# A change to a kernel

A Trainium2 kernel in raw Bass. Each change is traced through the code before it is run; then its result is given, and at the end why.

## The inputs

The reference program's inputs, by name, type and shape:

~~~text
x: float32 [128, 512]
src: int32 [4096]
dst: int32 [4096]
edge_attr_4: float32 [4096, 4]
edge_attr_8: float32 [4096, 8]
L0_gnn_ln1_w: float32 [512]
L0_gnn_ln1_b: float32 [512]
L0_gnn_w_in: float32 [1536, 512]
L0_gnn_b_in: float32 [1536]
L0_gnn_w_out: float32 [512, 512]
L0_gnn_b_out: float32 [512]
L0_gnn_ln2_w: float32 [512]
L0_gnn_ln2_b: float32 [512]
L0_gnn_w1: float32 [2048, 512]
L0_gnn_b1: float32 [2048]
L0_gnn_w2: float32 [512, 2048]
L0_gnn_b2: float32 [512]
L1_gnn_W_up0: float32 [128, 128]
L1_gnn_W_up1: float32 [128, 128]
L1_gnn_W_mlp1: float32 [8, 64]
L1_gnn_W_mlp2: float32 [64, 64]
L1_gnn_W_mlp3: float32 [64, 64]
L1_gnn_W_mlp4: float32 [64, 512]
L1_gnn_W_out0: float32 [256, 128]
L1_gnn_W_out1: float32 [256, 128]
L2_gnn_W1: float32 [512, 1024]
L2_gnn_b1: float32 [1024]
L2_gnn_W2: float32 [1024, 512]
L2_gnn_b2: float32 [512]
L2_gnn_eps: float32 [1]
L3_gnn_W1: float32 [512, 64]
L3_gnn_b1: float32 [64]
L3_gnn_W2: float32 [64, 512]
L3_gnn_b2: float32 [512]
~~~

## The kernel

This version passes the check below. Parts that the changes do not touch are left out, as marked.

~~~python
import concourse.bass as bass
from concourse import mybir
from contextlib import ExitStack
N = 128
D = 512
DB = D // 128
E = 4096
EC = E // 128
SB = 4
SBC = EC // SB
HALF = 512
H = 8
DH = D // H
F0 = 4 * D
F0B = F0 // 128
F2 = 2 * D
F2B = F2 // 128
F3 = 64
MUL = 128
RB = 8
HID = 64
EPS = 1e-5
NEG = -1e9
SILU_2MOM = 1.679177
AVG_NEIGH = 10.0
T_SOFT, T_NORM2, T_H1 = 10, 20, 28
WARM = 8
UNROLL = 4
C_BQK, C_BV, C_LN1W, C_LN1B, C_LN2W, C_LN2B = 0, 8, 12, 16, 20, 24
C_B1, C_L2B1, C_EPS, C_Y = 28, 44, 52, 53
C_ALL = C_Y + 4 * EC
def gnn_stack(nc, x_d, cols_d, idx_d, srow_d, feat_d, wm1_d, wm23_d, w4_d, brow_d, b31_d,
              wqk_d, wv_d, wout_d, w1_d, w2_d, wup_d, wo_d, l2w1_d, l2w2_d, l3w1_d, l3w2_d, out_d):
    f32, bf16, f32r, i32 = mybir.dt.float32, mybir.dt.bfloat16, mybir.dt.float32r, mybir.dt.int32
    ALU, ACT, AX = mybir.AluOpType, mybir.ActivationFunctionType, mybir.AxisListType
    ctx = ExitStack()
    with ctx:
        base = (nc.sbuf_base + 63) // 64 * 64
        size = {f32: 4, f32r: 4, i32: 4, bf16: 2}
        def at(name, offset, shape, dt):
            return nc.alloc_sbuf_tensor_at(name, shape, dt, offset=offset)
        cursor = [base]
        def sb(name, shape, dt):
            n = size[dt]
            for s in shape[1:]:
                n *= s
            t = at(name, cursor[0], shape, dt)
            cursor[0] += (n + 63) // 64 * 64
            return t
# ... lines 50 to 67 left out
        l3w1 = sb("l3w1", [128, DB, F3], f32)
        l3w2 = sb("l3w2", [F3 + 1, D], f32)
# ... lines 70 to 80 left out
        ohs = at("ohs", o_w2, [128, EC, 128], bf16)
        ohd = at("ohd", o_w2 + EC * 256, [128, EC, 128], bf16)
# ... lines 83 to 93 left out
        xup_hi = at("xup_hi", o_w2, [128, D], f32r)
        xup_lo = at("xup_lo", o_w2 + 2048, [128, D], f32r)
# ... lines 96 to 99 left out
        assert 16384 + UNROLL * 3072 <= 4 * F0B * D
        warm = sb("warm", [128, D], bf16)
        cols = sb("cols", [128, C_ALL], f32)
        idx_i = sb("idx_i", [128, 2, EC], i32)
        end_f = sb("end_f", [128, 2, EC], f32)
        brow = sb("brow", [128, 3, D], f32)
        b31 = sb("b31", [1, F3], f32)
        ones = sb("ones", [1, 128], f32)
        ident = sb("ident", [128, 128], f32)
        iota_row = sb("iota_row", [128, 128], f32)
        iota_rb = sb("iota_rb", [128, 128], bf16)
        iota_p = sb("iota_p", [128, 1], f32)
        neghalf = sb("neghalf", [128, 1], f32)
        eps1 = sb("eps1", [128, 1], f32)
        mask = sb("mask", [128, 128], f32)
        adj = sb("adj", [128, 128], f32)
        cnt_sd = sb("cnt_sd", [128, 128], f32)
        cnt_ds = sb("cnt_ds", [128, 128], f32)
        xs = sb("xs", [128, D], f32)
        hn = sb("hn", [128, D], f32)
        zn = sb("zn", [128, D], f32)
        xr = sb("xr", [128, D], f32)
        un = sb("un", [128, D], f32)
        hT = sb("hT", [128, DB, 128], f32)
        stats = sb("stats", [128, 6], f32)
        mv = sb("mv", [128, 2], f32)
        ve = sb("ve", [128, 1], f32)
        rstd = sb("rstd", [128, 1], f32)
        vn = sb("vn", [128, D], f32)
        smax = sb("smax", [128, H], f32)
        ssum = sb("ssum", [128, H], f32)
        srec = sb("srec", [128, H], f32)
        oT = sb("oT", [128, DB, 128], f32)
        r3 = sb("r3", [128, F3 + 1], f32)
        zT = sb("zT", [F3 + 1, 128], f32)
        assert cursor[0] <= nc.sbuf_usable_end, (cursor[0], nc.sbuf_usable_end)
        P = [ctx.enter_context(nc.psum_tensor(f"bank{i}", [128, 512], f32)) for i in range(8)]
        def sem(name):
            return ctx.enter_context(nc.semaphore(name))
        in_x, in_cols, in_idx, in_srow, in_feat, in_wm = (sem(f"in_{n}") for n in ("x", "cols", "idx", "srow", "feat", "wm"))
        in_w4, in_brow, in_wqk, in_wv, in_wout = (sem(f"in_{n}") for n in ("w4", "brow", "wqk", "wv", "wout"))
        in_small = sem("in_small")
        in_w1 = [sem(f"in_w1_{j}") for j in range(4)]
        in_w2 = [sem(f"in_w2_{j}") for j in range(4)]
        in_l2w1, in_l2w2, out_sent = sem("in_l2w1"), sem("in_l2w2"), sem("out_sent")
        consts_ready, iota_cast, zeroed, idx_cast = (
            sem(n) for n in ("consts_ready", "iota_cast", "zeroed", "idx_cast"))
        warm_ready = sem("warm_ready")
        var_ready, rstd_ready, dve_chain = sem("var_ready"), sem("rstd_ready"), sem("dve_chain")
        h_ready, hT_ready, hT_act, hT_dve = sem("h_ready"), sem("hT_ready"), sem("hT_act"), sem("hT_dve")
        rad_mm, rad_act, split_ready, w4_split = sem("rad_mm"), sem("rad_act"), sem("split_ready"), sem("w4_split")
        hi_ready, tpw_mm, tpw_act, tpw_dve = sem("hi_ready"), sem("tpw_mm"), sem("tpw_act"), sem("tpw_dve")
        onehots, counts_mm, counts_ready = sem("onehots"), sem("counts_mm"), sem("counts_ready")
        qk_mm, v_mm, qk_ready, v_ready = sem("qk_mm"), sem("v_mm"), sem("qk_ready"), sem("v_ready")
        scores_mm, max_ready, exp_ready, prob_ready = sem("scores_mm"), sem("max_ready"), sem("exp_ready"), sem("prob_ready")
        probT_mm, probT_act, probT_dve = sem("probT_mm"), sem("probT_act"), sem("probT_dve")
        o_mm, o_ready, proj_mm, hb_ready, xr_ready = (
            sem("o_mm"), sem("o_ready"), sem("proj_mm"), sem("hb_ready"), sem("xr_ready"))
        up_mm, up_act, up_dve, down_mm, res_ready = sem("up_mm"), sem("up_act"), sem("up_dve"), sem("down_mm"), sem("res_ready")
# ... lines 159 to 164 left out
        rst_mm, rst_ready, up2_mm, up2_act, up2_dve, down2_mm, hb2_ready = (
            sem(n) for n in ("rst_mm", "rst_ready", "up2_mm", "up2_act", "up2_dve", "down2_mm", "hb2_ready"))
        r3_mm, r3_ready, z3_mm, z3_ready, out_mm, out_ready = (
            sem(n) for n in ("r3_mm", "r3_ready", "z3_mm", "z3_ready", "out_mm", "out_ready"))
        by_dve = (4, 5, 7, 8)
        def taken(c):
            n = sum(1 for k in by_dve if k <= c)
            return (tpw_dve, n) if c in by_dve else (tpw_act, c + 1 - n)
        def y_of(c, m):
            return cols[:, bass.ds(C_Y + 4 * c + m, 1)]
        block = ctx.enter_context(nc.Block())
        @block.sync
        def _(sp):
            sp.dma_start(xs[:, :], x_d).then_inc(in_x, 16)
            sp.dma_start(idx_i[:, :, :], idx_d).then_inc(in_idx, 16)
            sp.dma_start(cols[:, :], cols_d).then_inc(in_cols, 16)
            sp.dma_start(w4[:, :], w4_d).then_inc(in_w4, 16)
            sp.dma_start(wqk[:, :, :], wqk_d).then_inc(in_wqk, 16)
            sp.dma_start(wv[:, :, :], wv_d).then_inc(in_wv, 16)
            sp.dma_start(brow[:, :, :], brow_d.partition_broadcast(128)).then_inc(in_brow, 16)
            sp.dma_start(wout[:, :, :], wout_d).then_inc(in_wout, 16)
            sp.dma_start(wup[:, :, :], wup_d).then_inc(in_small, 16)
            sp.dma_start(wo[:, :, :], wo_d).then_inc(in_small, 16)
            sp.dma_start(l3w1[:, :, :], l3w1_d).then_inc(in_small, 16)
            sp.dma_start(l3w2[:, :], l3w2_d).then_inc(in_small, 16)
            sp.dma_start(b31[:, :], b31_d).then_inc(in_small, 16)
            sp.wait_ge(rad_mm, 12)
            sp.wait_ge(split_ready, 2 * SB)
            for j in range(4):
                sp.dma_start(w1[:, j, :, :], w1_d[:, j, :, :]).then_inc(in_w1[j], 16)
            sp.wait_ge(counts_mm, 2)
            for j in range(4):
                sp.dma_start(w2[:, 4 * j:4 * j + 4, :], w2_d[:, 4 * j:4 * j + 4, :]).then_inc(in_w2[j], 16)
            sp.wait_ge(up_mm, F0B)
            sp.dma_start(src_i[:, :], srow_d.partition_broadcast(128)).then_inc(in_srow, 16)
            sp.wait_ge(down_mm, 1)
            sp.dma_start(l2w1[:, :, :], l2w1_d).then_inc(in_l2w1, 16)
            sp.wait_ge(proj_mm, 1)
            sp.dma_start(l2w2[:, :, :], l2w2_d).then_inc(in_l2w2, 16)
            sp.wait_ge(out_ready, 1)
            sp.dma_start(out_d, un[:, :]).then_inc(out_sent, 16)
            sp.wait_ge(out_sent, 16)
        @block.gpsimd
        def _(pool):
            pool.memset(neghalf[:, :], -0.5).then_inc(consts_ready, 1)
            pool.iota(iota_row[:, :], pattern=[[1, 128]], base=0, channel_multiplier=0,
                      allow_small_or_imprecise_dtypes=True).then_inc(consts_ready, 1)
            pool.iota(iota_p[:, :], pattern=[[1, 1]], base=0, channel_multiplier=1,
                      allow_small_or_imprecise_dtypes=True).then_inc(consts_ready, 1)
            pool.memset(ones[:, :], 1.0).then_inc(consts_ready, 1)
            pool.memset(ident[:, :], 0.0).then_inc(zeroed, 1)
            pool.wait_ge(zeroed, 1)
            pool.affine_select(out=ident[:, :], in_=ident[:, :], compare_op=ALU.not_equal, fill=1.0,
                               base=0, pattern=[[-1, 128]], channel_multiplier=1).then_inc(consts_ready, 1)
            def root(n):
                pool.wait_ge(var_ready, n)
                pool.tensor_tensor(rstd[:, :], ve[:, :], neghalf[:, :], ALU.pow).then_inc(rstd_ready, 1)
            pool.wait_ge(consts_ready, 5)
            root(1)
            root(2)
            pool.wait_ge(h_ready, 1)
            pool.wait_ge(in_brow, 16)
            pool.tensor_tensor(un[:, :], hn[:, :], brow[:, 0, :], ALU.add).then_inc(hb_ready, 1)
            pool.tensor_tensor(xs[:, :], xs[:, :], brow[:, 1, :], ALU.add).then_inc(hb_ready, 1)
            root(3)
            pool.wait_ge(xr_ready, 1)
            pool.wait_ge(hb_ready, 2)
            pool.tensor_tensor(xs[:, :], xs[:, :], xr[:, :], ALU.add).then_inc(hb_ready, 1)
            root(4)
            pool.wait_ge(up_mm, F0B)
            pool.wait_ge(in_srow, 16)
            pool.wait_ge(idx_cast, 1)
            for c in range(EC):
                b = c % UNROLL
                if c >= UNROLL:
                    pool.wait_ge(gathered, c - UNROLL + 1)
                pool.tensor_scalar(gsel[b][:, :], src_i[:, c * 128:(c + 1) * 128], iota_p[:, :], None,
                                   ALU.is_equal).then_inc(gsel_ready, 1)
                if c >= UNROLL:
                    pool.wait_ge(scattered, c - UNROLL + 1)
                pool.tensor_scalar(oh[b][:, :], iota_row[:, :], end_f[:, 1, c:c + 1], None,
                                   ALU.is_equal).then_inc(oh_ready, 1)
            root(5)
            pool.wait_ge(h_ready, 5)
            pool.tensor_tensor(un[:, :], hn[:, :], brow[:, 2, :], ALU.add).then_inc(hb2_ready, 1)
            pool.wait_ge(hb2_ready, 1)
            pool.tensor_tensor(xs[:, :], xs[:, :], un[:, :], ALU.add).then_inc(hb2_ready, 1)
            root(6)
        @block.scalar
        def _(act):
            act.dma_start(feat[:, :, :], feat_d).then_inc(in_feat, 16)
            act.dma_start(wm1[:, :], wm1_d).then_inc(in_wm, 16)
            act.dma_start(wm23[:, :, :], wm23_d).then_inc(in_wm, 16)
            act.preload_act_table(ACT.Silu)
            def radial(layer):
                for s in range(SB):
                    act.wait_ge(rad_mm, SB * layer + s + 1)
                    scale = RB ** -0.5 if layer == 0 else SILU_2MOM * HID ** -0.5
                    act.activation(hid[layer % 2][:, s, :], P[4 + s][:, :], ACT.Silu,
                                   scale=scale).then_inc(rad_act, 1)
            def tpw_out(cs):
                for c in cs:
                    if c not in by_dve:
                        act.wait_ge(tpw_mm, c + 1)
                        act.activation(tpw[:, c, :], P[4 + c % 4][:, :], ACT.Copy,
                                       scale=SILU_2MOM * HID ** -0.5).then_inc(tpw_act, 1)
            def xn_out(w, b):
                for j in (2, 3):
                    act.activation(hT[:, j, :], P[1][:, (j - 2) * 128:(j - 1) * 128], ACT.Identity,
                                   scale=cols[:, w + j:w + j + 1],
                                   bias=cols[:, b + j:b + j + 1]).then_inc(hT_act, 1)
            radial(0)
            radial(1)
            act.wait_ge(in_cols, 16)
            act.wait_ge(hT_ready, 1)
            xn_out(C_LN1W, C_LN1B)
            radial(2)
            act.wait_ge(rad_act, 3 * SB)
            for s in range(SB):
                act.activation(stk[s][0:64, 0, :], hid[0][0:64, s, :], ACT.Copy).then_inc(hi_ready, 1)
                act.activation(stk[s][64:128, 1, :], hid[0][64:128, s, :], ACT.Copy).then_inc(hi_ready, 1)
            act.wait_ge(v_mm, 1)
            act.activation(vn[:, :], P[0][:, :], ACT.Copy).then_inc(v_ready, 1)
# ... lines 288 to 308 left out
            act.wait_ge(hT_ready, 3)
            act.activation(hT[:, 2:4, :], P[1][:, 0:256], ACT.Copy).then_inc(hT_act, 1)
            tpw_out(range(T_H1, EC))
            def weigh(c, k, first):
                act.wait_ge(oh_ready, c + 1)
                if not first:
                    act.wait_ge(scattered, c - UNROLL + 1)
                for m in range(4):
                    last = act.activation(ysel[k][:, m, :], oh[k][:, :], ACT.Copy, scale=y_of(c, m))
                last.then_inc(ysel_ready, 1)
            for k in range(UNROLL):
                weigh(k, k, True)
            with act.Fori(1, EC // UNROLL) as i:
                for k in range(UNROLL):
                    weigh(i * UNROLL + k, k, False)
            act.wait_ge(scattered, EC)
            act.activation(msg[:, 4:7, :], P[7][:, 0:384], ACT.Copy).then_inc(msg_act, 1)
            act.activation(msg[:, 7, :], P[7][:, 384:512], ACT.Copy, scale=3.0 ** -0.5).then_inc(msg_act, 1)
# ... lines 327 to 332 left out
            act.wait_ge(hT_ready, 4)
            act.activation(hT[:, 2:4, :], P[1][:, 0:256], ACT.Copy).then_inc(hT_act, 1)
        @block.vector
        def _(dve):
            chained = [0]
            def link(ins):
                chained[0] += 1
                ins.then_inc(dve_chain, 1)
                dve.wait_ge(dve_chain, chained[0])
            def stat(src):
                link(dve.bn_stats(stats[:, :], src))
                link(dve.bn_aggr(mv[:, :], stats[:, :]))
                dve.tensor_scalar(ve[:, :], mv[:, 1:2], EPS, None, ALU.add).then_inc(var_ready, 1)
            def relu_norm(n):
                stat(xs[:, :])
                link(dve.tensor_scalar(hn[:, :], xs[:, :], mv[:, 0:1], 0.0, ALU.subtract, ALU.max))
                dve.wait_ge(rstd_ready, n)
                ins = dve.tensor_scalar(hn[:, :], hn[:, :], rstd[:, :], None, ALU.mult)
                ins.then_inc(h_ready, 1)
            def affine_norm(src, n):
                stat(src)
                dve.wait_ge(rstd_ready, n)
                dve.tensor_scalar(zn[:, :], src, mv[:, 0:1], rstd[:, :], ALU.subtract, ALU.mult)\
                   .then_inc(h_ready, 1)
            def tpw_out(*cs):
                for c in cs:
                    assert c in by_dve
                    dve.wait_ge(tpw_mm, c + 1)
                    dve.tensor_scalar(tpw[:, c, :], P[4 + c % 4][:, :], SILU_2MOM * HID ** -0.5, None,
                                      ALU.mult).then_inc(tpw_dve, 1)
            dve.memset(warm[:, :], 0.0).then_inc(warm_ready, 1)
            dve.wait_ge(in_x, 16)
            relu_norm(1)
            dve.wait_ge(h_ready, 1)
            affine_norm(hn[:, :], 2)
            dve.wait_ge(consts_ready, 5)
            link(dve.tensor_copy(iota_rb[:, :], iota_row[:, :]))
            dve.wait_ge(in_idx, 16)
            dve.tensor_copy(end_f[:, :, :], idx_i[:, :, :]).then_inc(idx_cast, 1)
            dve.wait_ge(idx_cast, 1)
            def onehot(k, t, cs):
                for c in cs:
                    dve.tensor_scalar(t[:, c, :], iota_rb[:, :], end_f[:, k, c:c + 1], None,
                                      ALU.is_equal).then_inc(onehots, 1)
            onehot(0, ohs, range(4))
            dve.wait_ge(in_cols, 16)
            dve.wait_ge(hT_ready, 1)
            for j in (0, 1):
                dve.tensor_scalar(hT[:, j, :], P[0][:, j * 128:(j + 1) * 128],
                                  cols[:, C_LN1W + j:C_LN1W + j + 1], cols[:, C_LN1B + j:C_LN1B + j + 1],
                                  ALU.mult, ALU.add).then_inc(hT_dve, 1)
            dve.wait_ge(in_w4, 16)
            link(dve.tensor_copy(w4hi[:, :], w4[:, :]))
            dve.tensor_tensor(w4lo[:, :], w4[:, :], w4hi[:, :], ALU.subtract).then_inc(w4_split, 1)
            onehot(0, ohs, range(4, EC))
            onehot(1, ohd, range(EC))
            for s in range(SB):
                h = hid[0][:, s, :]
                dve.wait_ge(hi_ready, 2 * s + 1)
                dve.tensor_tensor(stk[s][64:128, 0, :], h[0:64, :], stk[s][0:64, 0, :],
                                  ALU.subtract).then_inc(split_ready, 1)
                dve.wait_ge(hi_ready, 2 * s + 2)
                dve.tensor_tensor(stk[s][0:64, 1, :], h[64:128, :], stk[s][64:128, 1, :],
                                  ALU.subtract).then_inc(split_ready, 1)
            for g in range(2):
                dve.wait_ge(qk_mm, g + 1)
                dve.tensor_tensor(qkT[:, 4 * g:4 * g + 4, :],
                                  P[2 + g][:, :].rearrange("p (b n) -> p b n", b=4),
                                  cols[:, C_BQK + 4 * g:C_BQK + 4 * g + 4].unsqueeze(2).broadcast_to([128, 4, 128]),
                                  ALU.add).then_inc(qk_ready, 1)
            dve.wait_ge(counts_mm, 2)
            link(dve.tensor_tensor(adj[:, :], P[1][:, 0:128], ident[:, :], ALU.add))
            dve.tensor_scalar(eps1[:, :], cols[:, C_EPS:C_EPS + 1], 1.0, None, ALU.add).then_inc(dve_chain, 1)
            link(dve.tensor_scalar(mask[:, :], adj[:, :], 0.5, NEG, ALU.is_lt, ALU.mult))
            chained[0] += 1
            dve.wait_ge(dve_chain, chained[0])
            dve.scalar_tensor_tensor(out=cnt_sd[:, :], in0=ident[:, :], scalar=eps1[:, :], in1=P[1][:, 0:128],
                                     op0=ALU.mult, op1=ALU.add).then_inc(counts_ready, 1)
            dve.tensor_tensor(cnt_ds[:, :], P[1][:, 128:256], ident[:, :], ALU.add).then_inc(counts_ready, 1)
            for g in range(2):
                dve.wait_ge(scores_mm, g + 1)
# ... lines 414 to 419 left out
                dve.tensor_scalar(smax[:, 4 * g:4 * g + 4], smax[:, 4 * g:4 * g + 4], -1.0, None,
                                  ALU.mult).then_inc(max_ready, 1)
            tpw_out(4, 5)
            for g in range(2):
                dve.wait_ge(exp_ready, 4 * g + 4)
                link(dve.reciprocal(srec[:, 4 * g:4 * g + 4], ssum[:, 4 * g:4 * g + 4]))
                for b in range(4):
                    s = 4 * g + b
                    dve.tensor_scalar(prob[:, s, :], prob[:, s, :], srec[:, s:s + 1], None,
                                      ALU.mult).then_inc(prob_ready, 1)
                if g == 0:
                    tpw_out(7, 8)
# ... lines 432 to 434 left out
            dve.tensor_tensor(oT[:, :, :], P[2][:, :].rearrange("p (b n) -> p b n", b=4),
                              cols[:, C_BV:C_BV + 4].unsqueeze(2).broadcast_to([128, 4, 128]),
                              ALU.add).then_inc(o_ready, 1)
            dve.wait_ge(proj_mm, 1)
            dve.wait_ge(hb_ready, 1)
            dve.tensor_tensor(xr[:, :], P[3][:, :], un[:, :], ALU.add).then_inc(xr_ready, 1)
            dve.wait_ge(xr_ready, 1)
            affine_norm(xr[:, :], 3)
            dve.wait_ge(hT_ready, 2)
            for j in (0, 1):
                dve.tensor_scalar(hT[:, j, :], P[0][:, j * 128:(j + 1) * 128],
                                  cols[:, C_LN2W + j:C_LN2W + j + 1], cols[:, C_LN2B + j:C_LN2B + j + 1],
                                  ALU.mult, ALU.add).then_inc(hT_dve, 1)
            for j in range(0, F0B, 2):
                dve.wait_ge(up_mm, j + 1)
                dve.tensor_scalar(hid0T[:, j, :], P[j % 3][:, 0:128], cols[:, C_B1 + j:C_B1 + j + 1], 0.0,
                                  ALU.add, ALU.max).then_inc(up_dve, 1)
            dve.wait_ge(down_mm, 1)
            dve.wait_ge(hb_ready, 3)
            dve.tensor_tensor(xs[:, :], P[3][:, :], xs[:, :], ALU.add).then_inc(res_ready, 1)
            dve.wait_ge(res_ready, 1)
            relu_norm(4)
            dve.wait_ge(hT_ready, 3)
            dve.tensor_copy(hT[:, 0:2, :], P[0][:, 0:256].rearrange("p (b n) -> p b n", b=2)).then_inc(hT_dve, 1)
            dve.wait_ge(lift_mm, 1)
            link(dve.tensor_scalar(xup_hi[:, :], P[2][:, :], MUL ** -0.5, None, ALU.mult))
            dve.scalar_tensor_tensor(out=xup_lo[:, :], in0=P[2][:, :], scalar=MUL ** -0.5, in1=xup_hi[:, :],
                                     op0=ALU.mult, op1=ALU.subtract).then_inc(lift_ready, 1)
            def messages(c, k, first):
                b = k % 2
                g, p, t = P[k], prod[k], tdot[b]
                w = tpw[:, bass.ds(c, 1), :].rearrange("p a (q u) -> p (a q) u", q=4)
                dve.wait_ge(gathered, c + 1)
                if not first:
                    dve.wait_ge(scattered, c - UNROLL + 1)
                dve.tensor_scalar(t[:, :], g[:, 128:256], y_of(c, 1), None, ALU.mult).then_inc(t_steps, 1)
                dve.tensor_tensor(p[:, 0:5:4, :], g[:, 0:128].unsqueeze(1).broadcast_to([128, 2, 128]),
                                  w[:, 0:2, :], ALU.mult)
                dve.wait_ge(t_steps, 3 * c + 1)
                dve.scalar_tensor_tensor(out=t[:, :], in0=g[:, 256:384], scalar=y_of(c, 2), in1=t[:, :],
                                         op0=ALU.mult, op1=ALU.add).then_inc(t_steps, 1)
                dve.wait_ge(t_steps, 3 * c + 2)
                dve.scalar_tensor_tensor(out=t[:, :], in0=g[:, 384:512], scalar=y_of(c, 3), in1=t[:, :],
                                         op0=ALU.mult, op1=ALU.add).then_inc(t_steps, 1)
                dve.tensor_tensor(p[:, 1:4, :], g[:, 128:512].rearrange("p (m u) -> p m u", m=3),
                                  w[:, 2:3, :].broadcast_to([128, 3, 128]), ALU.mult)
                dve.wait_ge(t_steps, 3 * c + 3)
                dve.tensor_tensor(p[:, 5, :], t[:, :], w[:, 3, :], ALU.mult).then_inc(prod_ready, 1)
            for k in range(UNROLL):
                messages(k, k, True)
            with dve.Fori(1, EC // UNROLL) as i:
                for k in range(UNROLL):
                    messages(i * UNROLL + k, k, False)
            dve.wait_ge(scattered, EC)
            dve.tensor_copy(msg[:, 0:4, :], P[6][:, :].rearrange("p (b n) -> p b n", b=4)).then_inc(msg_dve, 1)
            dve.wait_ge(msgT_mm, 1)
# ... lines 491 to 493 left out
            dve.scalar_tensor_tensor(out=xs[:, 0:128], in0=P[4][:, 0:128], scalar=final, in1=xs[:, 0:128],
                                     op0=ALU.mult, op1=ALU.add).then_inc(l1_done, 1)
            xv = xs[:, 128:512].rearrange("p (v m) -> p m v", m=3)
            dve.scalar_tensor_tensor(out=xv, in0=P[4][:, 128:512].rearrange("p (m v) -> p m v", m=3),
                                     scalar=final, in1=xv, op0=ALU.mult, op1=ALU.add).then_inc(l1_done, 1)
            dve.wait_ge(l1_done, 2)
            relu_norm(5)
            dve.wait_ge(rst_mm, 1)
            dve.tensor_copy(hT[:, :, :], P[0][:, :].rearrange("p (b n) -> p b n", b=4)).then_inc(rst_ready, 1)
            for j in range(0, F2B, 2):
                dve.wait_ge(up2_mm, j + 1)
                dve.tensor_scalar(hid2T[:, j, :], P[(1, 2, 4, 5)[j % 4]][:, 0:128], cols[:, C_L2B1 + j:C_L2B1 + j + 1], 0.0,
                                  ALU.add, ALU.max).then_inc(up2_dve, 1)
            dve.wait_ge(down2_mm, 1)
            dve.wait_ge(hb2_ready, 2)
            dve.tensor_tensor(xs[:, :], P[3][:, :], xs[:, :], ALU.add).then_inc(res_ready, 1)
            dve.wait_ge(res_ready, 2)
            relu_norm(6)
            dve.memset(r3[:, F3:F3 + 1], 1.0).then_inc(r3_ready, 1)
            dve.wait_ge(hT_ready, 4)
            dve.tensor_copy(hT[:, 0:2, :], P[0][:, 0:256].rearrange("p (b n) -> p b n", b=2)).then_inc(hT_dve, 1)
            dve.wait_ge(r3_mm, 1)
            dve.tensor_scalar(r3[:, 0:F3], P[2][:, 0:F3], 0.0, None, ALU.max).then_inc(r3_ready, 1)
            dve.wait_ge(z3_mm, 1)
            dve.tensor_copy(zT[:, :], P[4][0:F3 + 1, 0:128]).then_inc(z3_ready, 1)
            dve.wait_ge(out_mm, 1)
            dve.tensor_tensor(un[:, :], P[5][:, :], xs[:, :], ALU.add).then_inc(out_ready, 1)
        @block.tensor
        def _(pe):
            def transposes(src, n, dsts, signal):
                for j in range(n):
                    last = pe.transpose(dsts[j], src[j], ident[:, :])
                last.then_inc(signal, 1)
            def radial(layer):
                for s in range(SB):
                    if layer == 0:
                        pe.matmul(P[4 + s][:, :], wm1[:, :], feat[:, s, :], start=True, stop=True).then_inc(rad_mm, 1)
                    else:
                        pe.wait_ge(rad_act, SB * (layer - 1) + s + 1)
                        pe.matmul(P[4 + s][:, :], wm23[:, layer - 1, :], hid[(layer - 1) % 2][:, s, :],
                                  start=True, stop=True).then_inc(rad_mm, 1)
            def paths(cs):
                for c in cs:
                    s, half, col = c // SBC, c % SBC // 4, c % 4 * 128
                    if c >= 4:
                        pe.wait_ge(*taken(c - 4))
                    h = stk[s][:, half, col:col + 128]
                    pe.matmul(P[4 + c % 4][:, :], h, w4hi[:, :], start=True, stop=False)
                    pe.matmul(P[4 + c % 4][:, :], h, w4lo[:, :], start=False, stop=True).then_inc(tpw_mm, 1)
            def blocks(src):
                return [src[:, j * 128:(j + 1) * 128] for j in range(4)]
            two_banks = [P[j // 2][:, (j % 2) * 128:(j % 2 + 1) * 128] for j in range(4)]
            pe.wait_ge(warm_ready, 1)
            for _ in range(WARM):
                pe.matmul(P[0][:, :], warm[:, 0:128], warm[:, :], start=True, stop=True)
            pe.wait_ge(in_feat, 16)
            pe.wait_ge(in_wm, 32)
            radial(0)
            radial(1)
            pe.wait_ge(consts_ready, 5)
            pe.wait_ge(h_ready, 2)
            transposes(blocks(zn), 4, two_banks, hT_ready)
            radial(2)
            pe.wait_ge(in_wqk, 16)
            pe.wait_ge(hT_act, 2)
            pe.wait_ge(hT_dve, 2)
            for b in range(8):
                for j in range(DB):
                    last = pe.matmul(P[2 + b // 4][:, b % 4 * 128:(b % 4 + 1) * 128], wqk[:, j, b * 128:(b + 1) * 128],
                                     hT[:, j, :], start=j == 0, stop=j == DB - 1)
                if b % 4 == 3:
                    last.then_inc(qk_mm, 1)
            pe.wait_ge(in_wv, 16)
            for j in range(DB):
                last = pe.matmul(P[0][:, :], hT[:, j, :], wv[:, j, :], start=j == 0, stop=j == DB - 1)
            last.then_inc(v_mm, 1)
            pe.wait_ge(onehots, 2 * EC)
            for g, (a, b) in enumerate(((ohs, ohd), (ohd, ohs))):
                for c in range(EC):
                    last = pe.matmul(P[1][:, g * 128:(g + 1) * 128], a[:, c, :], b[:, c, :],
                                     start=c == 0, stop=c == EC - 1)
                last.then_inc(counts_mm, 1)
            pe.wait_ge(qk_ready, 2)
# ... lines 577 to 607 left out
            paths(range(T_SOFT, T_NORM2))
            pe.wait_ge(h_ready, 3)
            transposes(blocks(zn), 4, two_banks, hT_ready)
            pe.wait_ge(hT_act, 4)
            pe.wait_ge(hT_dve, 4)
            def down(j):
                if j % 4 == 0:
                    pe.wait_ge(in_w2[j // 4], 16)
                if j % 2:
                    pe.wait_ge(up_act, j // 2 + 1)
                else:
                    pe.wait_ge(up_dve, j // 2 + 1)
                return pe.matmul(P[3][:, :], hid0T[:, j, :], w2[:, j, :], start=j == 0, stop=j == F0B - 1)
# ... lines 621 to 632 left out
            pe.wait_ge(in_small, 80)
            pe.wait_ge(h_ready, 4)
            views = [hn[:, 0:128]] + [hn[:, 128 + m:512:3] for m in range(3)]
            transposes(views, 4, two_banks, hT_ready)
# ... lines 637 to 643 left out
            pe.wait_ge(lift_ready, 1)
            pe.wait_ge(*taken(EC - 1))
            def gather(c, k, first):
                pe.wait_ge(gsel_ready, c + 1)
                if not first:
                    pe.wait_ge(prod_ready, c - UNROLL + 1)
                pe.matmul(P[k][:, :], gsel[k][:, :], xup_hi[:, :], start=True, stop=False)
                pe.matmul(P[k][:, :], gsel[k][:, :], xup_lo[:, :], start=False, stop=True).then_inc(gathered, 1)
            def scatter(c, k, first, last):
                p, y = prod[k], ysel[k]
                pe.wait_ge(ysel_ready, c + 1)
                pe.wait_ge(prod_ready, c + 1)
                pe.matmul(P[6][:, :], y[:, 0, :], p[:, 0:4, :], start=first, stop=last, skip_group_check=True)
                for m in range(3):
                    pe.matmul(P[7][:, m * 128:(m + 1) * 128], y[:, m + 1, :], p[:, 4, :],
                              start=first and m == 0, stop=last, skip_group_check=True)
                pe.matmul(P[7][:, 384:512], oh[k][:, :], p[:, 5, :], start=False, stop=last,
                          skip_group_check=True).then_inc(scattered, 1)
            for k in range(UNROLL):
                gather(k, k, True)
# ... lines 664 to 680 left out
            pe.wait_ge(msgT_act, 1)
            for n, (j, ja) in enumerate(((0, 7), (4, 1), (5, 2), (6, 3))):
                g = 0 if n == 0 else 2
                pe.matmul(P[4][:, n * 128:(n + 1) * 128], msgT[:, j, :], wo[:, g, :], start=True, stop=False)
                last = pe.matmul(P[4][:, n * 128:(n + 1) * 128], msgT[:, ja, :], wo[:, g + 1, :], start=False, stop=True)
            last.then_inc(l1_mm, 1)
            pe.wait_ge(h_ready, 5)
            for j in range(DB):
                last = pe.matmul(P[0][:, j * 128:(j + 1) * 128], hn[:, j * 128:(j + 1) * 128], cnt_sd[:, :],
                                 start=True, stop=True)
            last.then_inc(rst_mm, 1)
            pe.wait_ge(rst_ready, 1)
            pe.wait_ge(in_l2w1, 16)
            pe.wait_ge(in_l2w2, 16)
            pe.wait_ge(l1_done, 2)
            def down2(j):
                if j % 2:
                    pe.wait_ge(up2_act, j // 2 + 1)
                else:
                    pe.wait_ge(up2_dve, j // 2 + 1)
                return pe.matmul(P[3][:, :], hid2T[:, j, :], l2w2[:, j, :], start=j == 0, stop=j == F2B - 1)
# ... lines 702 to 704 left out
                                     start=j == 0, stop=j == DB - 1, skip_group_check=True)
                last.then_inc(up2_mm, 1)
                if f >= 2:
                    down2(f - 2)
            down2(F2B - 2)
            down2(F2B - 1).then_inc(down2_mm, 1)
            pe.wait_ge(h_ready, 6)
            transposes(blocks(hn), 4, two_banks, hT_ready)
            pe.matmul(P[2][:, 0:F3], ones[:, :], b31[:, :], start=True, stop=False)
            pe.wait_ge(hT_dve, 6)
            pe.wait_ge(hT_act, 6)
            for j in range(DB):
                last = pe.matmul(P[2][:, 0:F3], hT[:, j, :], l3w1[:, j, :], start=False, stop=j == DB - 1)
            last.then_inc(r3_mm, 1)
            pe.wait_ge(r3_ready, 2)
            pe.matmul(P[4][0:F3 + 1, 0:128], r3[:, :], cnt_ds[:, :], start=True, stop=True).then_inc(z3_mm, 1)
            pe.wait_ge(z3_ready, 1)
            pe.matmul(P[5][:, :], zT[:, :], l3w2[:, :], start=True, stop=True).then_inc(out_mm, 1)
def kernel(**inputs):
    import numpy as np
    import concourse.bacc as bacc
    from concourse import mybir as _mybir
    from concourse.bass_utils import run_bass_kernel_spmd
    a = {k: np.asarray(v) for k, v in inputs.items()}
    def per_partition(v):
        return v.reshape(-1, 128).T
    def k_major(w):
        return w.reshape(-1, 128, w.shape[1]).transpose(1, 0, 2)
    def twice(w):
        r, c = w.shape
        t = np.zeros((2 * r, 2 * c), w.dtype)
        t[:r, :c] = w
        t[r:, c:] = w
        return t
    b_in = a['L0_gnn_b_in']
    w_in = a['L0_gnn_w_in']
    src, dst = a['src'].astype(np.int32), a['dst'].astype(np.int32)
    y = a['edge_attr_4'].reshape(EC, 128, 4).transpose(1, 0, 2).reshape(128, 4 * EC)
    w2b = np.concatenate([a['L3_gnn_W2'], a['L3_gnn_b2'][None]], 0)
    arrays = {
        'x': a['x'],
        'cols': np.concatenate([per_partition(b_in[:2 * D]), per_partition(b_in[2 * D:]),
                                per_partition(a['L0_gnn_ln1_w']), per_partition(a['L0_gnn_ln1_b']),
                                per_partition(a['L0_gnn_ln2_w']), per_partition(a['L0_gnn_ln2_b']),
                                per_partition(a['L0_gnn_b1']), per_partition(a['L2_gnn_b1']),
                                np.broadcast_to(a['L2_gnn_eps'], (128, 1)), y], 1),
        'idx': np.stack([src.reshape(EC, 128).T, dst.reshape(EC, 128).T], 1),
        'srow': src,
        'feat': a['edge_attr_8'].reshape(SB, 2, HALF, RB).transpose(1, 3, 0, 2).reshape(2 * RB, SB, HALF),
        'wm1': twice(a['L1_gnn_W_mlp1']),
        'wm23': np.stack([twice(a['L1_gnn_W_mlp2']), twice(a['L1_gnn_W_mlp3'])], 1),
        'w4': np.concatenate([a['L1_gnn_W_mlp4']] * 2, 0),
        'brow': np.concatenate([a['L0_gnn_b_out'], a['L0_gnn_b2'], a['L2_gnn_b2']]),
        'b31': a['L3_gnn_b1'][None],
        'wqk': k_major(w_in[:2 * D].T),
        'wv': k_major(w_in[2 * D:].T),
        'wout': k_major(a['L0_gnn_w_out'].T),
        'w1': k_major(a['L0_gnn_w1'].T).reshape(128, DB, 4, 512).transpose(0, 2, 1, 3),
        'w2': k_major(a['L0_gnn_w2'].T),
        'wup': np.stack([a['L1_gnn_W_up0'], a['L1_gnn_W_up1']], 1),
        'wo': np.concatenate([k_major(a['L1_gnn_W_out0']), k_major(a['L1_gnn_W_out1'])], 1),
        'l2w1': k_major(a['L2_gnn_W1']),
        'l2w2': k_major(a['L2_gnn_W2']),
        'l3w1': k_major(a['L3_gnn_W1']),
        'l3w2': w2b,
    }
    arrays = {f"in_{k}": np.ascontiguousarray(v) for k, v in arrays.items()}
    nc = bacc.Bacc("TRN2", target_bir_lowering=False, num_devices=1)
    args = [nc.dram_tensor(k, v.shape, _mybir.dt.from_np(v.dtype), kind="ExternalInput").ap() for k, v in arrays.items()]
    out = nc.dram_tensor("out", (N, D), _mybir.dt.float32, kind="ExternalOutput").ap()
    gnn_stack(nc, *args, out)
    r = run_bass_kernel_spmd(nc, [arrays], core_ids=[0])
    return r.results[0]["out"]
~~~

## The check

Each version is built for the chip and then run in the instruction-level simulator with its race detector on. The run must end, and the outputs must be finite and agree with the reference within bounds. A version can fail by a data race, a semaphore race, a deadlock, NaN or inf, wrong values, a read of memory that it has not written, or a refusal by the build. The simulator fills memory that was never written with NaN and refuses most reads of bytes that still belong to an earlier tile.

## Change 1, to the kernel above

~~~diff
--- before.py
+++ after.py
@@ -23,8 +23,9 @@
 NEG = -1e9
 SILU_2MOM = 1.679177
 AVG_NEIGH = 10.0
-T_SOFT, T_NORM2, T_H1 = 10, 20, 28
-WARM = 8
+T_SOFT, T_NORM2, T_H1 = 12, 22, 29
+POOL_OH = 10
+WARM = 11
 UNROLL = 4
 C_BQK, C_BV, C_LN1W, C_LN1B, C_LN2W, C_LN2B = 0, 8, 12, 16, 20, 24
 C_B1, C_L2B1, C_EPS, C_Y = 28, 44, 52, 53
@@ -103,13 +104,14 @@
         idx_i = sb("idx_i", [128, 2, EC], i32)
         end_f = sb("end_f", [128, 2, EC], f32)
         brow = sb("brow", [128, 3, D], f32)
-        b31 = sb("b31", [1, F3], f32)
-        ones = sb("ones", [1, 128], f32)
+        b31 = sb("b31", [128, F3], f32)
         ident = sb("ident", [128, 128], f32)
         iota_row = sb("iota_row", [128, 128], f32)
         iota_rb = sb("iota_rb", [128, 128], bf16)
         iota_p = sb("iota_p", [128, 1], f32)
         neghalf = sb("neghalf", [128, 1], f32)
+        nscale = sb("nscale", [128, 1], f32)
+        cnt_n = sb("cnt_n", [128, 128], f32)
         eps1 = sb("eps1", [128, 1], f32)
         mask = sb("mask", [128, 128], f32)
         adj = sb("adj", [128, 128], f32)
@@ -149,6 +151,7 @@
         h_ready, hT_ready, hT_act, hT_dve = sem("h_ready"), sem("hT_ready"), sem("hT_act"), sem("hT_dve")
         rad_mm, rad_act, split_ready, w4_split = sem("rad_mm"), sem("rad_act"), sem("split_ready"), sem("w4_split")
         hi_ready, tpw_mm, tpw_act, tpw_dve = sem("hi_ready"), sem("tpw_mm"), sem("tpw_act"), sem("tpw_dve")
+        onehots_pool = sem("onehots_pool")
         onehots, counts_mm, counts_ready = sem("onehots"), sem("counts_mm"), sem("counts_ready")
         qk_mm, v_mm, qk_ready, v_ready = sem("qk_mm"), sem("v_mm"), sem("qk_ready"), sem("v_ready")
         scores_mm, max_ready, exp_ready, prob_ready = sem("scores_mm"), sem("max_ready"), sem("exp_ready"), sem("prob_ready")
@@ -187,7 +190,7 @@
             sp.dma_start(wo[:, :, :], wo_d).then_inc(in_small, 16)
             sp.dma_start(l3w1[:, :, :], l3w1_d).then_inc(in_small, 16)
             sp.dma_start(l3w2[:, :], l3w2_d).then_inc(in_small, 16)
-            sp.dma_start(b31[:, :], b31_d).then_inc(in_small, 16)
+            sp.dma_start(b31[:, :], b31_d.partition_broadcast(128)).then_inc(in_small, 16)
             sp.wait_ge(rad_mm, 12)
             sp.wait_ge(split_ready, 2 * SB)
             for j in range(4):
@@ -201,9 +204,11 @@
             sp.dma_start(l2w1[:, :, :], l2w1_d).then_inc(in_l2w1, 16)
             sp.wait_ge(proj_mm, 1)
             sp.dma_start(l2w2[:, :, :], l2w2_d).then_inc(in_l2w2, 16)
-            sp.wait_ge(out_ready, 1)
-            sp.dma_start(out_d, un[:, :]).then_inc(out_sent, 16)
-            sp.wait_ge(out_sent, 16)
+            for g in range(2):
+                half = slice(g * 256, g * 256 + 256)
+                sp.wait_ge(out_ready, g + 1)
+                sp.dma_start(out_d[:, half], un[:, half]).then_inc(out_sent, 16)
+            sp.wait_ge(out_sent, 32)
         @block.gpsimd
         def _(pool):
             pool.memset(neghalf[:, :], -0.5).then_inc(consts_ready, 1)
@@ -211,7 +216,6 @@
                       allow_small_or_imprecise_dtypes=True).then_inc(consts_ready, 1)
             pool.iota(iota_p[:, :], pattern=[[1, 1]], base=0, channel_multiplier=1,
                       allow_small_or_imprecise_dtypes=True).then_inc(consts_ready, 1)
-            pool.memset(ones[:, :], 1.0).then_inc(consts_ready, 1)
             pool.memset(ident[:, :], 0.0).then_inc(zeroed, 1)
             pool.wait_ge(zeroed, 1)
             pool.affine_select(out=ident[:, :], in_=ident[:, :], compare_op=ALU.not_equal, fill=1.0,
@@ -219,9 +223,13 @@
             def root(n):
                 pool.wait_ge(var_ready, n)
                 pool.tensor_tensor(rstd[:, :], ve[:, :], neghalf[:, :], ALU.pow).then_inc(rstd_ready, 1)
-            pool.wait_ge(consts_ready, 5)
+            pool.wait_ge(consts_ready, 4)
             root(1)
             root(2)
+            pool.wait_ge(idx_cast, 1)
+            for c in range(EC - POOL_OH, EC):
+                pool.tensor_scalar(ohd[:, c, :], iota_row[:, :], end_f[:, 1, c:c + 1], None,
+                                   ALU.is_equal).then_inc(onehots_pool, 1)
             pool.wait_ge(h_ready, 1)
             pool.wait_ge(in_brow, 16)
             pool.tensor_tensor(un[:, :], hn[:, :], brow[:, 0, :], ALU.add).then_inc(hb_ready, 1)
@@ -246,8 +254,10 @@
                                    ALU.is_equal).then_inc(oh_ready, 1)
             root(5)
             pool.wait_ge(h_ready, 5)
-            pool.tensor_tensor(un[:, :], hn[:, :], brow[:, 2, :], ALU.add).then_inc(hb2_ready, 1)
-            pool.wait_ge(hb2_ready, 1)
+            pool.tensor_tensor(xs[:, :], xs[:, :], brow[:, 2, :], ALU.add).then_inc(hb2_ready, 1)
+            pool.wait_ge(rstd_ready, 5)
+            pool.tensor_scalar(un[:, :], hn[:, :], rstd[:, :], None, ALU.mult).then_inc(hb2_ready, 1)
+            pool.wait_ge(hb2_ready, 2)
             pool.tensor_tensor(xs[:, :], xs[:, :], un[:, :], ALU.add).then_inc(hb2_ready, 1)
             root(6)
         @block.scalar
@@ -274,10 +284,10 @@
                                    scale=cols[:, w + j:w + j + 1],
                                    bias=cols[:, b + j:b + j + 1]).then_inc(hT_act, 1)
             radial(0)
-            radial(1)
             act.wait_ge(in_cols, 16)
             act.wait_ge(hT_ready, 1)
             xn_out(C_LN1W, C_LN1B)
+            radial(1)
             radial(2)
             act.wait_ge(rad_act, 3 * SB)
             for s in range(SB):
@@ -349,6 +359,9 @@
                 dve.wait_ge(rstd_ready, n)
                 ins = dve.tensor_scalar(hn[:, :], hn[:, :], rstd[:, :], None, ALU.mult)
                 ins.then_inc(h_ready, 1)
+            def relu_center():
+                stat(xs[:, :])
+                dve.tensor_scalar(hn[:, :], xs[:, :], mv[:, 0:1], 0.0, ALU.subtract, ALU.max).then_inc(h_ready, 1)
             def affine_norm(src, n):
                 stat(src)
                 dve.wait_ge(rstd_ready, n)
@@ -365,7 +378,7 @@
             relu_norm(1)
             dve.wait_ge(h_ready, 1)
             affine_norm(hn[:, :], 2)
-            dve.wait_ge(consts_ready, 5)
+            dve.wait_ge(consts_ready, 4)
             link(dve.tensor_copy(iota_rb[:, :], iota_row[:, :]))
             dve.wait_ge(in_idx, 16)
             dve.tensor_copy(end_f[:, :, :], idx_i[:, :, :]).then_inc(idx_cast, 1)
@@ -374,7 +387,7 @@
                 for c in cs:
                     dve.tensor_scalar(t[:, c, :], iota_rb[:, :], end_f[:, k, c:c + 1], None,
                                       ALU.is_equal).then_inc(onehots, 1)
-            onehot(0, ohs, range(4))
+            onehot(0, ohs, range(12))
             dve.wait_ge(in_cols, 16)
             dve.wait_ge(hT_ready, 1)
             for j in (0, 1):
@@ -384,8 +397,8 @@
             dve.wait_ge(in_w4, 16)
             link(dve.tensor_copy(w4hi[:, :], w4[:, :]))
             dve.tensor_tensor(w4lo[:, :], w4[:, :], w4hi[:, :], ALU.subtract).then_inc(w4_split, 1)
-            onehot(0, ohs, range(4, EC))
-            onehot(1, ohd, range(EC))
+            onehot(0, ohs, range(12, EC))
+            onehot(1, ohd, range(EC - POOL_OH))
             for s in range(SB):
                 h = hid[0][:, s, :]
                 dve.wait_ge(hi_ready, 2 * s + 1)
@@ -453,12 +466,14 @@
             dve.wait_ge(hb_ready, 3)
             dve.tensor_tensor(xs[:, :], P[3][:, :], xs[:, :], ALU.add).then_inc(res_ready, 1)
             dve.wait_ge(res_ready, 1)
-            relu_norm(4)
+            relu_center()
             dve.wait_ge(hT_ready, 3)
             dve.tensor_copy(hT[:, 0:2, :], P[0][:, 0:256].rearrange("p (b n) -> p b n", b=2)).then_inc(hT_dve, 1)
+            dve.wait_ge(rstd_ready, 4)
+            link(dve.tensor_scalar(nscale[:, :], rstd[:, :], MUL ** -0.5, None, ALU.mult))
             dve.wait_ge(lift_mm, 1)
-            link(dve.tensor_scalar(xup_hi[:, :], P[2][:, :], MUL ** -0.5, None, ALU.mult))
-            dve.scalar_tensor_tensor(out=xup_lo[:, :], in0=P[2][:, :], scalar=MUL ** -0.5, in1=xup_hi[:, :],
+            link(dve.tensor_scalar(xup_hi[:, :], P[2][:, :], nscale[:, :], None, ALU.mult))
+            dve.scalar_tensor_tensor(out=xup_lo[:, :], in0=P[2][:, :], scalar=nscale[:, :], in1=xup_hi[:, :],
                                      op0=ALU.mult, op1=ALU.subtract).then_inc(lift_ready, 1)
             def messages(c, k, first):
                 b = k % 2
@@ -497,7 +512,9 @@
             dve.scalar_tensor_tensor(out=xv, in0=P[4][:, 128:512].rearrange("p (m v) -> p m v", m=3),
                                      scalar=final, in1=xv, op0=ALU.mult, op1=ALU.add).then_inc(l1_done, 1)
             dve.wait_ge(l1_done, 2)
-            relu_norm(5)
+            relu_center()
+            dve.wait_ge(rstd_ready, 5)
+            dve.tensor_scalar(cnt_n[:, :], cnt_sd[:, :], rstd[:, :], None, ALU.mult).then_inc(h_ready, 1)
             dve.wait_ge(rst_mm, 1)
             dve.tensor_copy(hT[:, :, :], P[0][:, :].rearrange("p (b n) -> p b n", b=4)).then_inc(rst_ready, 1)
             for j in range(0, F2B, 2):
@@ -505,19 +522,24 @@
                 dve.tensor_scalar(hid2T[:, j, :], P[(1, 2, 4, 5)[j % 4]][:, 0:128], cols[:, C_L2B1 + j:C_L2B1 + j + 1], 0.0,
                                   ALU.add, ALU.max).then_inc(up2_dve, 1)
             dve.wait_ge(down2_mm, 1)
-            dve.wait_ge(hb2_ready, 2)
+            dve.wait_ge(hb2_ready, 3)
             dve.tensor_tensor(xs[:, :], P[3][:, :], xs[:, :], ALU.add).then_inc(res_ready, 1)
             dve.wait_ge(res_ready, 2)
-            relu_norm(6)
+            relu_center()
             dve.memset(r3[:, F3:F3 + 1], 1.0).then_inc(r3_ready, 1)
             dve.wait_ge(hT_ready, 4)
             dve.tensor_copy(hT[:, 0:2, :], P[0][:, 0:256].rearrange("p (b n) -> p b n", b=2)).then_inc(hT_dve, 1)
+            dve.wait_ge(rstd_ready, 6)
             dve.wait_ge(r3_mm, 1)
-            dve.tensor_scalar(r3[:, 0:F3], P[2][:, 0:F3], 0.0, None, ALU.max).then_inc(r3_ready, 1)
+            link(dve.scalar_tensor_tensor(out=r3[:, 0:F3], in0=P[2][:, 0:F3], scalar=rstd[:, :], in1=b31[:, :],
+                                          op0=ALU.mult, op1=ALU.add))
+            dve.tensor_scalar(r3[:, 0:F3], r3[:, 0:F3], 0.0, None, ALU.max).then_inc(r3_ready, 1)
             dve.wait_ge(z3_mm, 1)
             dve.tensor_copy(zT[:, :], P[4][0:F3 + 1, 0:128]).then_inc(z3_ready, 1)
-            dve.wait_ge(out_mm, 1)
-            dve.tensor_tensor(un[:, :], P[5][:, :], xs[:, :], ALU.add).then_inc(out_ready, 1)
+            for g in range(2):
+                half = slice(g * 256, g * 256 + 256)
+                dve.wait_ge(out_mm, g + 1)
+                dve.tensor_tensor(un[:, half], P[5 + g][:, 0:256], xs[:, half], ALU.add).then_inc(out_ready, 1)
         @block.tensor
         def _(pe):
             def transposes(src, n, dsts, signal):
@@ -549,10 +571,10 @@
             pe.wait_ge(in_feat, 16)
             pe.wait_ge(in_wm, 32)
             radial(0)
-            radial(1)
-            pe.wait_ge(consts_ready, 5)
+            pe.wait_ge(consts_ready, 4)
             pe.wait_ge(h_ready, 2)
             transposes(blocks(zn), 4, two_banks, hT_ready)
+            radial(1)
             radial(2)
             pe.wait_ge(in_wqk, 16)
             pe.wait_ge(hT_act, 2)
@@ -567,7 +589,8 @@
             for j in range(DB):
                 last = pe.matmul(P[0][:, :], hT[:, j, :], wv[:, j, :], start=j == 0, stop=j == DB - 1)
             last.then_inc(v_mm, 1)
-            pe.wait_ge(onehots, 2 * EC)
+            pe.wait_ge(onehots, 2 * EC - POOL_OH)
+            pe.wait_ge(onehots_pool, POOL_OH)
             for g, (a, b) in enumerate(((ohs, ohd), (ohd, ohs))):
                 for c in range(EC):
                     last = pe.matmul(P[1][:, g * 128:(g + 1) * 128], a[:, c, :], b[:, c, :],
@@ -684,9 +707,9 @@
                 pe.matmul(P[4][:, n * 128:(n + 1) * 128], msgT[:, j, :], wo[:, g, :], start=True, stop=False)
                 last = pe.matmul(P[4][:, n * 128:(n + 1) * 128], msgT[:, ja, :], wo[:, g + 1, :], start=False, stop=True)
             last.then_inc(l1_mm, 1)
-            pe.wait_ge(h_ready, 5)
+            pe.wait_ge(h_ready, 6)
             for j in range(DB):
-                last = pe.matmul(P[0][:, j * 128:(j + 1) * 128], hn[:, j * 128:(j + 1) * 128], cnt_sd[:, :],
+                last = pe.matmul(P[0][:, j * 128:(j + 1) * 128], hn[:, j * 128:(j + 1) * 128], cnt_n[:, :],
                                  start=True, stop=True)
             last.then_inc(rst_mm, 1)
             pe.wait_ge(rst_ready, 1)
@@ -708,18 +731,19 @@
                     down2(f - 2)
             down2(F2B - 2)
             down2(F2B - 1).then_inc(down2_mm, 1)
-            pe.wait_ge(h_ready, 6)
+            pe.wait_ge(h_ready, 7)
             transposes(blocks(hn), 4, two_banks, hT_ready)
-            pe.matmul(P[2][:, 0:F3], ones[:, :], b31[:, :], start=True, stop=False)
             pe.wait_ge(hT_dve, 6)
             pe.wait_ge(hT_act, 6)
             for j in range(DB):
-                last = pe.matmul(P[2][:, 0:F3], hT[:, j, :], l3w1[:, j, :], start=False, stop=j == DB - 1)
+                last = pe.matmul(P[2][:, 0:F3], hT[:, j, :], l3w1[:, j, :], start=j == 0, stop=j == DB - 1)
             last.then_inc(r3_mm, 1)
             pe.wait_ge(r3_ready, 2)
             pe.matmul(P[4][0:F3 + 1, 0:128], r3[:, :], cnt_ds[:, :], start=True, stop=True).then_inc(z3_mm, 1)
             pe.wait_ge(z3_ready, 1)
-            pe.matmul(P[5][:, :], zT[:, :], l3w2[:, :], start=True, stop=True).then_inc(out_mm, 1)
+            for g in range(2):
+                pe.matmul(P[5 + g][:, 0:256], zT[:, :], l3w2[:, g * 256:g * 256 + 256],
+                          start=True, stop=True).then_inc(out_mm, 1)
 def kernel(**inputs):
     import numpy as np
     import concourse.bacc as bacc
@@ -755,7 +779,7 @@
         'wm23': np.stack([twice(a['L1_gnn_W_mlp2']), twice(a['L1_gnn_W_mlp3'])], 1),
         'w4': np.concatenate([a['L1_gnn_W_mlp4']] * 2, 0),
         'brow': np.concatenate([a['L0_gnn_b_out'], a['L0_gnn_b2'], a['L2_gnn_b2']]),
-        'b31': a['L3_gnn_b1'][None],
+        'b31': a['L3_gnn_b1'],
         'wqk': k_major(w_in[:2 * D].T),
         'wv': k_major(w_in[2 * D:].T),
         'wout': k_major(a['L0_gnn_w_out'].T),
~~~

### Trace

1. The diff in order.
 - Constants: `T_SOFT, T_NORM2, T_H1` become 12, 22, 29; `POOL_OH = 10` is new; `WARM` becomes 11.
 - Buffers: `b31` becomes [128, 64]; `ones` goes; `nscale` [128, 1] and `cnt_n` [128, 128] arrive. The semaphore `onehots_pool` is new.
 - sync: `b31_d` is broadcast; the output leaves in two halves, `out_sent` to 32.
 - gpsimd: the `ones` memset goes, `consts_ready` waits become 4, ten `ohd` chunks are built here, and the layer-2 residual is recomputed into `xs` and `un`.
 - scalar and tensor: `radial(1)` moves behind the first LN exchange.
 - vector: `relu_center` replaces `relu_norm(4..6)`; `nscale`, `cnt_n` and an `r3` scale apply `rstd` later; 12 chunks of `ohs` are built early.
 - tensor: new onehot and `h_ready` counts, `cnt_n` as operand, no bias matmul, output in `P[5]` and `P[6]`.
 - host: `in_b31` becomes one-dimensional.

2. `consts_ready`. Remaining increments: `neghalf`, `iota_row`, `iota_p`, `affine_select`, which is 4. The printed waits on gpsimd, vector and tensor all say 4. The only printed readers of `ones` were in the removed bias matmul. No wait for 5 remains in view.

3. Gpsimd onehots. Does the new `pool.wait_ge(idx_cast, 1)` close a cycle? The vector queue needs `rstd_ready` 1 and 2 before it casts the indices; gpsimd runs `root(1)` and `root(2)` before its new wait, so the cast can happen. The loop covers c = 22, 23, …, 31; the vector covers `ohd` 0..21 and `ohs` 0..31. `onehots` ends at 12 + 20 + 22 = 54 = 64 − 10, and `onehots_pool` at 10; tensor waits for both. The operands are SBUF, as in the later `oh` build, which also uses `iota_row` and a column of `end_f`. `ohd` is bf16 and 0 or 1 is exact there.

4. These writes, and `ohs` 4..11, come earlier than before. Could older bytes lie there? `ohs` and `ohd` fill `o_w2` to `o_w2 + 16384`. Other allocations in lines 70 to 93 are left out. The printed hint is that w1's load waits for `rad_mm` 12 and `split_ready`, while w2's waits for `counts_mm`, so the radial buffers appear to belong with w1. No printed overlap shows a conflict.

5. The moved radial layer. Tensor now runs radial 0 (`rad_mm` 1..4), transposes into `P[0]`, `P[1]`, then radial 1 waiting `rad_act` 1..4. Scalar does radial 0, waits `hT_ready` 1, does `xn_out`, then waits `rad_mm` 5. Transposes need only `h_ready` 2, so no cycle. `P[4+s]` is rewritten after `rad_act` s+1 says it was read. For radial 2 slice 0, scalar overwrites `hid[0]` after `rad_mm` 9; the matmul reading it was number 5, and the Trainium skill's TensorE page has matmuls completing in program order. Ordered.

6. Does `w4hi`, written after `hT_ready` 1, depend on radial 1 being finished, which it formerly was? Radial 2 was unfinished then too, and still needed `wm23` and `hid[1]`; `feat` and `wm1` serve radial 0, which still precedes the transposes. `hid[0]` remains live for later anyway. The earlier signal releases nothing on the printed lines.

7. `T_SOFT` at 12. Tensor's path c = 11 needs `taken(7)`, which is `tpw_dve` 3. Vector takes 7 after `exp_ready` 4, having taken 4 and 5 after both scores. For c = 10, `taken(6)` is `tpw_act` 5: scalar takes 0, 1, 2, 3, 6, which agrees. The scalar and tensor order in lines 288–308 and 577–607 is left out; a cycle would follow, for one, if scalar waited for path 11 ahead of the first exps. That cannot be decided from view. `range(T_SOFT, T_NORM2)` and `range(T_H1, EC)` use the same names, so the counts meet.

8. `h_ready` now: relu_norm 1, affine 2, affine 3, center 4, center 5, `cnt_n` 6, center 7. Tensor waits 4, 6, 7 and gpsimd waits 5. The last three waits find exactly the producer they need.

9. Is the deferred scaling right? `rstd` is positive, so relu((x−m)·r) = r·relu(x−m).
 - Layer 1: `P[2]` rows are nodes, because `xup_hi` is contracted with `gsel` over nodes; `nscale` is `rstd`·MUL^−0.5 per node. Both hi and lo use it.
 - Layer 2: `hn` and `cnt_n` are contracted over the node partition; scaling row n of `cnt_sd` equals scaling row n of `hn`.
 - Layer 3: `P[2][:, 0:F3]` has nodes as rows; `rstd` multiplies, `b31` adds, then max with 0.
 The algebra holds in each place.

10. `rstd` and `ve` lifetimes. `nscale` reads after `rstd_ready` 4 and is linked; `root(5)` needs `var_ready` 5, far later on vector. `cnt_n` reads after 5; tensor's `rst_mm` follows `h_ready` 6, and vector passes `rst_mm` before the next `stat`. Gpsimd's own read of `rstd` is followed by `wait_ge(hb2_ready, 2)` before `root(6)`. For `ve`, `stat` 5 follows vector's wait for `rstd_ready` 4 and `stat` 6 its wait for 5, so neither overwrites a value still being read.

11. Gpsimd residual. Its first `xs` add waits `h_ready` 5, given by the very instruction that last reads `xs` on vector. `un = hn * rstd` waits `rstd_ready` 5; `hb2_ready` 2 precedes the second `xs` add, making 3. Vector waits 3 before reading `xs` and before writing `hn` again. Result: xs + b2 + hn·rstd, the old sum. The waits named are what the GPSIMD page asks between Pool instructions in any cross-core case.

12. `hn` overwrites. Center 4 follows `hb_ready` 3, after gpsimd's `un` read; center 5 follows `hT_ready` 3, after tensor's views; center 7 follows `rst_mm` and `hb2_ready` 3. All readers are finished.

13. `b31` on vector has no `in_small` wait of its own. Tensor waits `in_small` 80 (five DMAs of 16) before the transposes that give `hT_ready` 3, and vector waits that. The load is ordered transitively. `b31_d` of 64 elements broadcasts to [128, 64], like `srow_d`. In layer 3 the first `r3` write is linked before the in-place max; the memset column gives `r3_ready` 1 and max gives 2.

14. `P[2]` now starts with `start=j == 0`, so the removed bias matmul leaves no missing initialisation. The scaled ops take one PSUM tensor and one SBUF tensor, legal by the PSUM page's one-PSUM-input rule.

15. Output. Tensor writes `P[5]` and `P[6]`, 256 columns each, in separate banks. Old `P[6]` contents were copied by vector before `msg_dve`, many waits earlier; `P[5]` readers precede `down2_mm`. Halves of `un` and `out_d` are disjoint; `out_ready` 1 and 2 gate them, and the final wait is for the full 32. SBUF grows 64 bytes net (−512, +64, +512), checked by an assert.

16. Weighing: every printed count and lifetime closes. The riskiest new access is gpsimd's early `ohd` write and its read by the counts matmul, closed by `pe.wait_ge(onehots_pool, POOL_OH)`. Residual doubt rests on unseen softmax ordering and aliases. The forecast is a pass.

Verdict before the run: it passes the check (chance of passing: 83 in 100).

### Result

The version passed the check.

## Why change 1 passed

A near version failed with a data race:

~~~text
RaceCondition: Single-core race (core 0)
READ(rstd_130) without proper synchronization with prior op WRITE(rstd_130) which is Pool instruction #92, but this READ is only synchronized with Pool instructions through #91.
Prior Instruction I-337 :  PL TensorTensor wait:S[var_ready]>=5 out=[dt.float32@rstd_130_set:[[1, 128], [1, 1]]] in=[dt.float32@ve_129_set:[[1, 128], [1, 1]], dt.float32@neghalf_113_set:[[1, 128], [1, 1]]] op=AluOpType.pow  update:S[rstd_ready]++1
[cut]
~~~

From that version to this one:

~~~diff
--- before.py
+++ after.py
@@ -135,5 +135,4 @@
         r3 = sb("r3", [128, F3 + 1], f32)
         zT = sb("zT", [F3 + 1, 128], f32)
-        print("FREE", nc.sbuf_usable_end - cursor[0])
         assert cursor[0] <= nc.sbuf_usable_end, (cursor[0], nc.sbuf_usable_end)
         P = [ctx.enter_context(nc.psum_tensor(f"bank{i}", [128, 512], f32)) for i in range(8)]
@@ -257,4 +256,5 @@
             pool.wait_ge(h_ready, 5)
             pool.tensor_tensor(xs[:, :], xs[:, :], brow[:, 2, :], ALU.add).then_inc(hb2_ready, 1)
+            pool.wait_ge(rstd_ready, 5)
             pool.tensor_scalar(un[:, :], hn[:, :], rstd[:, :], None, ALU.mult).then_inc(hb2_ready, 1)
             pool.wait_ge(hb2_ready, 2)
~~~

The easiest place to break is the new read of `rstd` on the engine that writes it. `root(5)` issues the `pow` into `rstd`; after it come `pool.wait_ge(h_ready, 5)`, an add on `xs`, and `pool.tensor_scalar(un[:, :], hn[:, :], rstd[:, :], None, ALU.mult)`. The `h_ready` value comes from the vector engine's `relu_center`, which does not wait for `rstd`, so it says nothing about the `pow`. `pool.wait_ge(rstd_ready, 5)` does: the fifth increment is attached to that `pow`.

The near version lacked only this wait, and had a `print` besides. Its message names the prior write as `I-337`, a `pow` with `S[var_ready]>=5`, which is `root(5)`, Pool instruction #92. The read was synchronized only through #91. The text is cut before the reader; it is likely the `un` multiply, since the differing line stands directly before it.

The deciding rule follows from the message and the added line: the race detector does not take program order on Pool as ordering a read after a write, so a completion wait or an explicit drain is needed. The old kernel had no such read: `un` was `hn` plus `brow`, and vector scaled `hn` after its own `rstd_ready` wait. Effect of the near version on a chip: not run.

The trace in hindsight. The forecast was right. Step 11 decided it: it quotes "`un = hn * rstd` waits `rstd_ready` 5", the very wait the near version lacked. Step 10 covers the other side, the overwrite by `root(6)`, held off by `hb2_ready` 2. Recounts agree: `onehots` 54 plus 10, `h_ready` 1 to 7, `tpw_dve` 3, `tpw_act` 5, net 64 bytes. Steps 4 and 7 rested on left-out lines, the aliases around `o_w2` and the softmax order; the pass settles both for the simulator only. Step 16 ranked the `ohd` chunks as the riskiest access; the near run shows that the `rstd` read was at least as easy to get wrong.

To carry over. When a change moves a scaling onto Pool, so that Pool reads a value which Pool itself wrote earlier, look for a wait that shows that write complete, such as one on its own semaphore at the required count, or for an explicit drain; a wait on another engine's signal that does not depend on the write does not replace it.
